# Two graph layers: gated message passing, then per-destination multi-head edge attention

A Trainium2 kernel in raw Bass, and a series of changes to it. Each change is traced through the code, then its result is given.

The kernel handles 25,000 edges in 49 groups of 512 and 50,000 nodes in 49 groups of 1,024 rows. In the edge phase the Pool queue gathers rows of `x` by source into `wide`, PE turns them and multiplies, ACT applies the activations, DVE sums runs of edges with a masked scan, and the Pool queue scatters the sums into `agg_d`. A node phase then normalises each node group and stores `x1` and `out`. An attention phase gathers `x1` by destination into `rows` and by source into `ahead`, which reuses the `node_work` buffer, and scatters the finished rows over `out`. Every engine runs its own program; counted semaphores order them, and each gather or scatter group of four DMAs adds 4 × 16 = 64 to one semaphore of its family.

## The inputs

The reference program's inputs, by name, type and shape:

~~~text
x: float32 [50000, 96]
src: int32 [25000]
dst: int32 [25000]
edge_attr_32: float32 [25000, 32]
edge_attr_96: float32 [25000, 96]
L0_gnn_mW1: float32 [128, 96]
L0_gnn_mb1: float32 [96]
L0_gnn_mW2: float32 [96, 96]
L0_gnn_mb2: float32 [96]
L0_gnn_gW1: float32 [128, 96]
L0_gnn_gb1: float32 [96]
L0_gnn_gW2: float32 [96, 1]
L0_gnn_gb2: float32 [1]
L0_gnn_uW1: float32 [192, 96]
L0_gnn_ub1: float32 [96]
L0_gnn_uW2: float32 [96, 96]
L0_gnn_ub2: float32 [96]
L0_gnn_ln_g: float32 [96]
L0_gnn_ln_b: float32 [96]
L1_gnn_Wq: float32 [96, 96]
L1_gnn_bq: float32 [96]
L1_gnn_Wk: float32 [96, 96]
L1_gnn_bk: float32 [96]
L1_gnn_We: float32 [96, 96]
L1_gnn_be: float32 [96]
L1_gnn_Wv: float32 [96, 96]
L1_gnn_bv: float32 [96]
~~~

## The kernel

This version passes the check below. Parts that the changes do not touch are left out, as marked.

~~~python
from contextlib import ExitStack
import numpy as np
import concourse.bass as bass
from concourse import mybir
P = 128
N, E, D, DE = 50000, 25000, 96, 32
HEADS = 8
HD = D // HEADS
DH = D + HEADS
EJ = 4
EROWS = P * EJ
EGROUPS = -(-E // EROWS)
EFULL = EGROUPS - 1
ETAIL = E - EFULL * EROWS
ETAIL_J, ETAIL_P = ETAIL // P, ETAIL % P
ETILES = EGROUPS * EJ
TQ = 96
TFULL, TTAIL = E // P, E % P
NJ = 8
NROWS = P * NJ
NGROUPS = -(-N // NROWS)
ZJ = 10
ZSTEPS = -(-N // (P * ZJ))
XSLOTS = 4
AHEAD = 24
EDGE_LEAD, LEAD, NODE_PLACES = 8, 22, 16
EA_FROM = (0, 1, 5, 16, 27, 38, EGROUPS)
NEEDS = 4
GTURNS = 4
FAR = 1 << 20
BANK = 512
MAGIC = 0x5F3759DF
EPS = 1e-5
F32 = mybir.dt.float32
I32 = mybir.dt.int32
ALU = mybir.AluOpType
ACT = mybir.ActivationFunctionType
assert TTAIL == ZSTEPS
assert EGROUPS == NGROUPS and 2 * TQ < TFULL < ETILES and ETAIL_P
assert AHEAD > LEAD and NODE_PLACES < AHEAD
def per_slot(i, slots=2):
    return 16 * (i // slots + 1)
def of_group(g, turns=2):
    return 16 * EJ * (g // turns + 1)
def build(nc, x, src, dst, ea32, ea96, mW1, mb1, mW2, mb2, gW1, gb1, gW2, gb2, uW1, ub1, uW2, ub2,
          ln_g, ln_b, Wq, bq, Wk, bk, We, be, Wv, bv, ident_c, heads_c, spare_c, bounds_c, out):
    with ExitStack() as ctx:
        def sb(name, shape, dt=F32):
            return ctx.enter_context(nc.sbuf_tensor(name, shape, dt))
        def sem(name):
            return ctx.enter_context(nc.semaphore(name))
        agg_d = nc.dram_tensor("agg_d", [ZSTEPS * P * ZJ, D], F32).ap()
        x1_d = agg_d[0:N, :]
        cont_d = nc.dram_tensor("cont_d", [1, EGROUPS * EROWS + EJ], F32).ap()
        ident = sb("ident", [P, P])
# ... lines 56 to 66 left out
        zeros = sb("zeros", [P, ZJ * D])
        src_i = sb("src_i", [P, EGROUPS, EJ], I32)
        group_dst = sb("group_dst", [1, EGROUPS + 1])
        starts_ends = sb("starts_ends", [1, 2, NGROUPS])
# ... lines 71 to 79 left out
        wide = sb("wide", [P, EGROUPS * EJ, D + DE])
        rows = wide[:, :, 0:D]
        x_in = sb("x_in", [P, XSLOTS, NJ * D])
        tile_rows = x_in[0:TQ, :, :].rearrange("q s f -> q (s f)").rearrange("q (n h p) -> q n h p", h=3, p=P)
# ... lines 84 to 98 left out
        seg = sb("seg", [DH, 2, EROWS])
        ahead = node_work[:, :, :, :].rearrange("p k s f -> p (k s f)").rearrange("p (r j f) -> p r j f", j=EJ, f=D)
        ea = sb("ea", [P, 2, EJ, D])
        kS, kq, kqe = (t[0:D, :] for t in hidden[0:3])
# ... lines 103 to 110 left out
        ps = ctx.enter_context(nc.psum_tensor("ps", [P, 8, BANK], F32))
        spread_ends, spread_next, spread_cols = ps[0:NGROUPS, 4, 0:NGROUPS], ps[0:EGROUPS, 4, 64:64 + EGROUPS], ps[0:NGROUPS, 4, 128:130]
        counts = ps[0:1, 4, 192:192 + 2 * EGROUPS].rearrange("a (k g) -> a k g", k=2)
        def two_banks(b):
            return ps[:, b:b + 2, 0:EJ * D]
# ... lines 116 to 120 left out
        weights_loaded, index_loaded = sem("weights_loaded"), sem("index_loaded")
        first_loaded, src_loaded, ident_loaded = sem("first_loaded"), sem("src_loaded"), sem("ident_loaded")
        group_loaded = sem("group_loaded")
        src_cast, src_turned, src_made = sem("src_cast"), sem("src_turned"), sem("src_made")
        dst_cast, put_cast, dst_turned = sem("dst_cast"), sem("put_cast"), sem("dst_turned")
        centre_step = sem("centre_step")
        index_made, same_made, cont_stored = sem("index_made"), sem("same_made"), sem("cont_stored")
        needs_step, needs_made, spread, counted = sem("needs_step"), sem("needs_made"), sem("spread"), sem("counted")
        weights_made, zeros_stored = sem("weights_made"), sem("zeros_stored")
        xs_gathered = [sem(f"xs_gathered{t}") for t in range(GTURNS)]
        ea32_loaded = [sem(f"ea32_loaded{k}") for k in range(len(EA_FROM) - 1)]
        ein_turned, einT_copied = sem("ein_turned"), sem("einT_copied")
        hidden_summed, gelu_done = sem("hidden_summed"), sem("gelu_done")
        message_summed, gate_summed = sem("message_summed"), sem("gate_summed")
        tanh_done, gated = sem("tanh_done"), sem("gated")
        mask_loaded = [sem("mask_loaded0"), sem("mask_loaded1")]
        scanned, agg_summed, agg_copied = sem("scanned"), sem("agg_summed"), sem("agg_copied")
        agg_added = [sem("agg_added0"), sem("agg_added1")]
        agg_loaded = [sem("agg_loaded0"), sem("agg_loaded1")]
        x_loaded = [sem(f"x_loaded{s}") for s in range(XSLOTS)]
        x_turned, xT_copied, node_summed = sem("x_turned"), sem("xT_copied"), sem("node_summed")
        x_centred = sem("x_centred")
        node_gelu, update_summed = sem("node_gelu"), sem("update_summed")
        hg_made, xb_made, y_made = sem("hg_made"), sem("xb_made"), sem("y_made")
        stats_step, root_step, norms_ready = sem("stats_step"), sem("root_step"), sem("norms_ready")
        h_measured, y_measured = sem("h_measured"), sem("y_measured")
        x1_made, out_made = sem("x1_made"), sem("out_made")
        x1_stored = [sem("x1_stored0"), sem("x1_stored1")]
        out_stored = [sem("out_stored0"), sem("out_stored1")]
        xd_gathered = [sem(f"xd_gathered{t}") for t in range(3)]
        x1s_gathered = [sem(f"x1s_gathered{t}") for t in range(GTURNS)]
        ea_loaded = [sem("ea_loaded0"), sem("ea_loaded1")]
        cmask_loaded = [sem("cmask_loaded0"), sem("cmask_loaded1")]
        ops_turned, opsT_copied = sem("ops_turned"), sem("opsT_copied")
        k_summed, q_summed, e_summed, v_summed = (sem(n) for n in ("k_summed", "q_summed", "e_summed", "v_summed"))
        k_biased, kq_made, kqe_made = sem("k_biased"), sem("kq_made"), sem("kqe_made")
        heads_summed, clipped, score_made = sem("heads_summed"), sem("clipped"), sem("score_made")
        weighed, cscanned, seg_turned = sem("weighed"), sem("cscanned"), sem("seg_turned")
        z_step, hc_made, yc_made = sem("z_step"), sem("hc_made"), sem("yc_made")
        cstats_step, croot_step, cnorm_ready = sem("cstats_step"), sem("croot_step"), sem("cnorm_ready")
        fin_made = sem("fin_made")
        lnb_placed, folded = sem("lnb_placed"), sem("folded")
        spare_loaded, spare_cast = sem("spare_loaded"), sem("spare_cast")
        out_scattered = [sem(f"out_scattered{t}") for t in range(GTURNS)]
        edge_weights = [(mW1s[:], mW1), (gW1s[:], gW1), (mW2s[0:D, :], mW2), (gW2c[:], gW2), (uW1a[:], uW1[D:2 * D, :])]
        edge_biases = [(mb1s, mb1), (gb1s, gb1)]
        weights = [(heads, heads_c), (uW1x, uW1[0:D, :]), (Wqs, Wq), (Wks, Wk), (Wes, We)]
        biases = [(ub1s, ub1), (bqs, bq), (bks, bk), (bes, be)]
        EDGE_WEIGHTS = 16 * (len(edge_weights) + len(edge_biases) + 2)
        WEIGHTS = 16 * (len(weights) + len(biases) + 6)
        def slot_total(slot):
            return 16 * len(range(slot, NGROUPS, 2))
        def node_rows(t, g):
            at = min(g * NROWS, N - NROWS)
            return t[at:at + NROWS, :].rearrange("(p j) f -> p (j f)", j=NJ)
        block = ctx.enter_context(nc.Block(no_gpsimd_drain=True))
        @block.sync
        def _(sp):
            def tile_load(to, of, base, landed):
                sp.dma_start(to[:, 1, :], of[base + TQ * P:base + 2 * TQ * P].rearrange("(q p) -> q p", p=P)).then_inc(landed, 16)
                sp.dma_start(to[0:TFULL - 2 * TQ, 2, :], of[base + 2 * TQ * P:base + TFULL * P].rearrange("(q p) -> q p", p=P)).then_inc(landed, 16)
                sp.dma_start(to[TFULL - 2 * TQ:TFULL - 2 * TQ + 1, 2, 0:TTAIL - base], of[base + TFULL * P:E].rearrange("(a p) -> a p", a=1)).then_inc(landed, 16)
            for j in range(EJ):
                sp.dma_start(src_i[:, 0, j:j + 1], src[j * P:(j + 1) * P].rearrange("(p a) -> p a", a=1)).then_inc(group_loaded, 16)
            sp.dma_start(src_r[:, 0, :], src[0:TQ * P].rearrange("(q p) -> q p", p=P)).then_inc(first_loaded, 16)
            sp.dma_start(dst_r[:, 0, :], dst[0:TQ * P].rearrange("(q p) -> q p", p=P)).then_inc(index_loaded, 16)
# ... lines 187 to 193 left out
            def edge_attributes(k):
                a, b = EA_FROM[k] * EJ, min(EA_FROM[k + 1] * EJ, TFULL)
                sp.dma_start(wide[:, a:b, D:D + DE], ea32[a * P:b * P, :].rearrange("(j p) f -> p j f", p=P)).then_inc(ea32_loaded[k], 16)
                if EA_FROM[k + 1] == EGROUPS:
                    sp.dma_start(wide[0:ETAIL_P, TFULL, D:D + DE], ea32[TFULL * P:E, :]).then_inc(ea32_loaded[k], 16)
# ... lines 199 to 215 left out
            def update_step(i):
                s = i % 2
                if 5 <= i < NGROUPS + 5:
                    sp.wait_ge(x1_made, i - 4)
                    if i == NGROUPS + 4:
                        sp.wait_ge(x1_stored[s], slot_total(s))
                    sp.dma_start(node_rows(x1_d, i - 5), x1o[:, 1 - s, :]).then_inc(x1_stored[1 - s], 16)
                if 0 <= i + 3 < NGROUPS:
                    if i >= 1:
                        sp.wait_ge(xb_made, i)
                    sp.dma_start(x_in[:, (i + 3) % XSLOTS, :], node_rows(x, i + 3)).then_inc(x_loaded[(i + 3) % XSLOTS], 16)
                if 0 <= i + 2 < NGROUPS:
                    if i >= 0:
                        sp.wait_ge(node_summed, i + 1)
                    landed = [sp.value_load(need_agg[0:1, t, i + 2:i + 3], min_val=16 * EJ, max_val=EJ * slot_total(0)) for t in range(2)]
                    for t in range(2):
                        sp.wait_ge(agg_added[t], landed[t])
# ... lines 233 to 235 left out
                if i >= 6:
                    sp.wait_ge(out_made, i - 5)
                    if i == NGROUPS + 5:
                        sp.wait_ge(out_stored[1 - s], slot_total(1 - s))
                    sp.dma_start(node_rows(out, i - 6), oo[:, s, :]).then_inc(out_stored[s], 16)
            for i in range(-3, NGROUPS + 6):
                update_step(i)
            for g in range(EGROUPS):
                s = g % 2
                if g >= 2:
                    sp.wait_ge(ops_turned, (g - 1) * 3)
                if g == EFULL:
                    sp.dma_start(ea[:, s, 0:ETAIL_J, :], ea96[EFULL * EROWS:TFULL * P, :].rearrange("(j p) f -> p j f", p=P)).then_inc(ea_loaded[s], 16)
                    sp.dma_start(ea[0:ETAIL_P, s, ETAIL_J, :], ea96[TFULL * P:E, :]).then_inc(ea_loaded[s], 16)
                else:
                    sp.dma_start(ea[:, s, :, :], ea96[g * EROWS:(g + 1) * EROWS, :].rearrange("(j p) f -> p j f", p=P)).then_inc(ea_loaded[s], 16)
                if g >= 2:
                    sp.wait_ge(cscanned, g - 1)
                sp.dma_start(mask[:, s, :], cont_d[:, g * EROWS:(g + 1) * EROWS].broadcast_to([DH, EROWS])).then_inc(cmask_loaded[s], 16)
            for t in range(GTURNS):
                sp.wait_ge(out_scattered[t], of_group(EGROUPS - 1 - (EGROUPS - 1 - t) % GTURNS, GTURNS))
        @block.gpsimd
        def _(pool):
            def rows_at(index, g, j):
                return bass.IndirectOffsetOnAxis(ap=index[:, g, j:j + 1], axis=0)
            for g in range(EGROUPS):
                if g == 0:
                    pool.wait_ge(group_loaded, 16 * EJ)
                if g == 1:
                    pool.wait_ge(src_made, 1)
                if g == TQ // EJ:
                    pool.wait_ge(src_made, 2)
                if g >= GTURNS:
                    pool.wait_ge(xs_gathered[g % GTURNS], of_group(g - GTURNS, GTURNS))
                if g >= EDGE_LEAD:
                    pool.wait_ge(einT_copied, g - EDGE_LEAD + 1)
                for j in range(EJ):
                    pool.indirect_dma_start(rows[:, g * EJ + j, :], None, x, rows_at(src_i, g, j)).then_inc(xs_gathered[g % GTURNS], 16)
            pool.wait_ge(index_made, 2)
            pool.wait_ge(zeros_stored, 16 * ZSTEPS)
            for g in range(EGROUPS):
                pool.wait_ge(agg_copied, g + 1)
                if g >= 2:
                    pool.wait_ge(agg_added[g % 2], of_group(g - 2))
                for j in range(EJ):
                    pool.indirect_dma_start(agg_d, rows_at(put_at, g, j), rows[:, g * EJ + j, :], None).then_inc(agg_added[g % 2], 16)
            def needs_from(g):
                ahead_of = min(NEEDS, EGROUPS - g)
                _, values = nc.values_load_multi_w_load_instructions(need_x1[0:1, :, g:g + ahead_of], engines=[mybir.EngineType.Pool], min_val=16, max_val=slot_total(0))
                return [values[k::ahead_of] for k in range(ahead_of)]
            pool.wait_ge(needs_made, 2)
            needs = needs_from(0)
            for g in range(EGROUPS):
                pool.wait_ge(agg_added[g % 2], of_group(g))
                if g >= 3:
                    pool.wait_ge(xd_gathered[g % 3], of_group(g - 3, 3))
                for s in range(2):
                    pool.wait_ge(x1_stored[s], needs[g % NEEDS][s])
                for j in range(EJ):
                    pool.indirect_dma_start(rows[:, g * EJ + j, :], None, x1_d, rows_at(dst_at, g, j)).then_inc(xd_gathered[g % 3], 16)
                    if j == 0 and (g + 1) % NEEDS == 0 and g + 1 < EGROUPS:
                        needs = needs_from(g + 1)
            for s in range(2):
                pool.wait_ge(x1_stored[s], slot_total(s))
            def gather_src(g):
                if g >= GTURNS:
                    pool.wait_ge(x1s_gathered[g % GTURNS], of_group(g - GTURNS, GTURNS))
                if g >= LEAD:
                    pool.wait_ge(ops_turned, 3 * (g - LEAD) + 1)
                for j in range(EJ):
                    pool.indirect_dma_start(ahead[:, g % AHEAD, j, :], None, x1_d, rows_at(src_i, g, j)).then_inc(x1s_gathered[g % GTURNS], 16)
            def scatter_out(g):
                if g >= GTURNS:
                    pool.wait_ge(out_scattered[g % GTURNS], of_group(g - GTURNS, GTURNS))
                pool.wait_ge(fin_made, g + 1)
                for j in range(EJ):
                    pool.indirect_dma_start(out, rows_at(put_at, g, j), rows[:, g * EJ + j, :], None,
                                            bounds_check=N - 1, oob_is_err=False).then_inc(out_scattered[g % GTURNS], 16)
            for g in range(EGROUPS):
                if g == NODE_PLACES:
                    for s in range(2):
                        pool.wait_ge(out_stored[s], slot_total(s))
                gather_src(g)
            for g in range(EGROUPS):
                scatter_out(g)
            for t in range(GTURNS):
                pool.wait_ge(out_scattered[t], of_group(EGROUPS - 1 - (EGROUPS - 1 - t) % GTURNS, GTURNS))
        @block.tensor
        def _(pe):
            def turn(to, of, last=None):
                mmx = pe.transpose(to, of, ident[:, :])
                if last is not None:
                    mmx.then_inc(last, 1)
            def turn_tiles(at, of, parts, last):
                for h in parts:
                    n = min(TQ, ETILES - h * TQ)
                    m = pe.transpose(at[:, h * TQ:h * TQ + n], of[0:n, h, :], ident[0:n, 0:n])
                m.then_inc(last, 1)
# ... lines 334 to 350 left out
            pe.wait_ge(weights_made, 4)
            pe.transpose(ps[0:D, 3, 0:D + 1], mW2s[:, :], ident[0:D + 1, 0:D + 1]).then_inc(folded, 1)
            pe.wait_ge(folded, 2)
            pe.matmul(ps[0:D + 1, 2, 0:D], mW2T[:, :], uW1a[:, :], start=True, stop=True).then_inc(folded, 1)
            pe.wait_ge(folded, 4)
            def edge_step(i):
                s = i % 2
                if 0 <= i < EGROUPS:
                    pe.wait_ge(einT_copied, i + 1)
                    pe.matmul(ps[0:D, 2, :], mW1s[:, :], einT[:, s, :], start=True, stop=True).then_inc(hidden_summed, 1)
                    pe.matmul(ps[0:D, 3, :], gW1s[:, :], einT[:, s, :], start=True, stop=True).then_inc(hidden_summed, 1)
                if i + 1 < EGROUPS:
                    pe.wait_ge(xs_gathered[(i + 1) % GTURNS], of_group(i + 1, GTURNS))
                    if i + 1 in EA_FROM:
                        k = EA_FROM.index(i + 1)
                        pe.wait_ge(ea32_loaded[k], 16 if EA_FROM[k + 1] < EGROUPS else 32)
                    for j in range(EJ):
                        turn(ps[:, 1 - s, j * P:(j + 1) * P], wide[:, (i + 1) * EJ + j, :], ein_turned if j == EJ - 1 else None)
                if 0 <= i < EGROUPS:
                    pe.wait_ge(gelu_done, i * 2 + 1)
                    if i >= 1:
                        pe.wait_ge(scanned, i)
                    if i == 0:
                        pe.wait_ge(needs_step, 9)
                    pe.matmul(ps[0:D, 4, :], mU[:, :], gm1[:, :], start=True, stop=True).then_inc(message_summed, 1)
                    pe.wait_ge(gelu_done, i * 2 + 2)
                    if i == 0:
                        pe.wait_ge(index_made, 2)
# ... lines 379 to 388 left out
            pe.wait_ge(weights_made, 7)
            pe.wait_ge(einT_copied, EGROUPS)
            pe.wait_ge(gelu_done, 2 * EGROUPS)
            pe.wait_ge(scanned, EGROUPS)
            pe.wait_ge(tanh_done, EGROUPS)
            pe.wait_ge(agg_copied, EGROUPS)
            pe.wait_ge(lnb_placed, 2)
            def update_step(i):
                s, t = i % 2, (i + 1) % XSLOTS
                if i + 1 < NGROUPS:
                    pe.wait_ge(x_loaded[t], per_slot(i + 1, XSLOTS))
                    for j in range(NJ):
                        turn(ps[0:D, j // 4, (j % 4) * P:(j % 4 + 1) * P], x_in[:, t, j * D:(j + 1) * D],
                             x_turned if j == NJ - 1 else None)
                if i >= 0:
                    pe.wait_ge(node_gelu, i + 1)
                    for j in range(NJ):
                        m = pe.matmul(ps[:, 4 + 2 * s + j // 4, (j % 4) * D:(j % 4 + 1) * D],
                                      nT[:, s, j * P:(j + 1) * P], uW2s[:, :], start=False, stop=j % 4 == 3)
                    m.then_inc(update_summed, 1)
                if i + 1 < NGROUPS:
                    pe.wait_ge(agg_loaded[1 - s], per_slot(i + 1))
                    for j in range(NJ):
                        pe.matmul(ps[0:D, 2 + j // 4, (j % 4) * P:(j % 4 + 1) * P], agg_in[:, 1 - s, j * D:(j + 1) * D],
                                  ident[:, :], start=j % 4 == 0, stop=False, is_transpose=True)
                    pe.wait_ge(xT_copied, i + 2)
                    for b in range(2):
                        m = pe.matmul(ps[0:D, 2 + b, :], uW1x[:, :], xT[:, b, :], start=False, stop=True)
                    m.then_inc(node_summed, 1)
                    if i >= 1:
                        pe.wait_ge(hg_made, i)
                    for j in range(NJ):
                        m = pe.matmul(ps[:, 4 + 2 * (1 - s) + j // 4, (j % 4) * D:(j % 4 + 1) * D],
                                      xT[:, j // 4, (j % 4) * P:(j % 4 + 1) * P], centre[:, :], start=j % 4 == 0, stop=False)
                    m.then_inc(x_centred, 1)
            for i in range(-1, NGROUPS):
                update_step(i)
            pe.wait_ge(node_gelu, NGROUPS)
            pe.wait_ge(hg_made, NGROUPS)
            def sum_heads(i):
                if 0 <= i < EGROUPS:
                    pe.wait_ge(kqe_made, i + 1)
                    pe.matmul(ps[0:DH, 5, :], heads[:, :], kqe[:, :], start=True, stop=True).then_inc(heads_summed, 1)
            def attend_step(i):
# ... lines 433 to 442 left out
                        pe.wait_ge(cscanned, i)
                    pe.matmul(ps[0:DH, 6, :], Wvs[:, :], xsT, start=True, stop=True).then_inc(v_summed, 1)
                if i >= 1:
                    pe.wait_ge(cscanned, i)
                    for j in range(EJ):
                        m = pe.transpose(ps[:, 7, j * DH:(j + 1) * DH], seg[:, 1 - s, j * P:(j + 1) * P], ident[0:DH, 0:DH])
                    m.then_inc(seg_turned, 1)
                if i + 1 < EGROUPS:
                    n = i + 1
                    pe.wait_ge(x1s_gathered[n % GTURNS], of_group(n, GTURNS))
                    for j in range(EJ):
                        turn(ps[0:D, 0, j * P:(j + 1) * P], ahead[:, n % AHEAD, j, :], ops_turned if j == EJ - 1 else None)
                    sum_heads(i)
                    pe.wait_ge(xd_gathered[n % 3], of_group(n, 3))
                    for j in range(EJ):
                        turn(ps[0:D, 1, j * P:(j + 1) * P], rows[:, n * EJ + j, :], ops_turned if j == EJ - 1 else None)
                    pe.wait_ge(ea_loaded[n % 2], per_slot(n) + (0 if n < EFULL else 16))
                    for j in range(EJ):
                        turn(ps[0:D, 2, j * P:(j + 1) * P], ea[:, n % 2, j, :], ops_turned if j == EJ - 1 else None)
                else:
                    sum_heads(i)
            for i in range(-1, EGROUPS + 1):
                attend_step(i)
        @block.scalar
        def _(act):
# ... lines 468 to 489 left out
            def edge_step(i):
                s = i % 2
                if i >= 0:
                    act.wait_ge(hidden_summed, i * 2 + 1)
                    act.activation(gm[:, :], ps[0:D, 2, :], ACT.Gelu, bias=mb1s[:, 0:1]).then_inc(gelu_done, 1)
                    act.wait_ge(hidden_summed, i * 2 + 2)
                    act.activation(gg[:, :], ps[0:D, 3, :], ACT.Gelu, bias=gb1s[:, 0:1]).then_inc(gelu_done, 1)
                if i + 1 < EGROUPS:
                    act.wait_ge(ein_turned, i + 2)
                    act.activation(einT[:, 1 - s, :], ps[:, 1 - s, :], ACT.Copy).then_inc(einT_copied, 1)
                if i >= 0:
                    act.wait_ge(gate_summed, i + 1)
# ... lines 502 to 505 left out
            def update_step(i):
# ... lines 507 to 510 left out
                if i >= 4:
                    act.wait_ge(norms_ready, i)
                if 4 <= i < NGROUPS + 4:
                    if i >= 6:
# ... lines 515 to 520 left out
                def output(a, b):
                    if i >= 5:
                        for j in range(a, b):
                            o = act.activation(oo[:, 1 - s, j * D:(j + 1) * D], x1o[:, 1 - s, j * D:(j + 1) * D], ACT.Identity,
                                               scale=nscale[:, k, 2, j:j + 1])
                        if b == NJ:
                            o.then_inc(out_made, 1)
# ... lines 528 to 538 left out
            def attend_step(i):
# ... lines 540 to 549 left out
                if i + 1 < EGROUPS:
                    for b in range(3):
                        act.wait_ge(ops_turned, i * 3 + 4 + b)
                        act.activation(opT[1 - s][b], ps[0:D, b, :], ACT.Copy).then_inc(opsT_copied, 1)
                if 0 <= i < EGROUPS:
                    act.wait_ge(clipped, i + 1)
                    act.activation(score[:, :], clip[:, :], ACT.Exp).then_inc(score_made, 1)
            for t in range(2):
                act.wait_ge(x1_stored[t], slot_total(t))
            for i in range(-1, EGROUPS + 3):
                attend_step(i)
        @block.vector
        def _(dve):
# ... lines 563 to 575 left out
            dve.wait_ge(src_turned, 1)
            dve.tensor_copy(flat(src_i)[:, EJ:TQ], ps[:, 7, EJ:TQ]).then_inc(src_made, 1)
            dve.wait_ge(src_loaded, 48)
            dve.wait_ge(pads_set, 3)
# ... lines 580 to 587 left out
            dve.wait_ge(src_turned, 2)
            dve.tensor_copy(flat(src_i)[:, TQ:ETILES], ps[:, 7, TQ:ETILES]).then_inc(src_made, 1)
            dve.wait_ge(dst_turned, 1)
            dve.tensor_scalar(flat(dst_at), ps[:, 6, 0:ETILES], float(N - 1), None, ALU.min).then_inc(index_made, 1)
# ... lines 592 to 616 left out
            def centre_update():
                dve.wait_ge(weights_loaded, WEIGHTS)
                dve.tensor_scalar(centre[:, :], ident[0:D, 0:D], -1.0 / D, None, ALU.add).then_inc(weights_made, 1)
                dve.tensor_reduce(uW2m[:, 0:1], uW2s[:, :], mybir.AxisListType.X, ALU.add).then_inc(centre_step, 1)
                dve.wait_ge(centre_step, 1)
                dve.tensor_scalar(uW2m[:, 1:2], uW2m[:, 0:1], 1.0 / D, None, ALU.mult).then_inc(centre_step, 1)
                dve.wait_ge(centre_step, 2)
                dve.tensor_scalar(uW2s[:, :], uW2s[:, :], uW2m[:, 1:2], None, ALU.subtract).then_inc(weights_made, 1)
# ... lines 625 to 629 left out
            def edge_step(i):
                s = i % 2
                if i < EGROUPS:
# ... lines 633 to 635 left out
                    dve.wait_ge(mask_loaded[s], per_slot(i))
                    before = seg[0:D, 1 - s, EROWS - 1:EROWS] if i >= 1 else 0.0
                    dve.tensor_tensor_scan(seg[0:D, s, :], mask[0:D, s, :], ps[0:D, 4, :], before, ALU.mult, ALU.add).then_inc(scanned, 1)
                if i >= 1:
                    dve.wait_ge(agg_summed, i)
                    dve.tensor_copy(rows[:, (i - 1) * EJ:i * EJ, :],
                                    ps[:, 6 + (1 - s), 0:EJ * D].rearrange("p (j f) -> p j f", j=EJ)).then_inc(agg_copied, 1)
                if i == 3:
# ... lines 644 to 651 left out
            def rows_of(t, s):
                return t[:, s, :].rearrange("p (j f) -> p j f", j=NJ)
            def norm_op(k, apart, squares, var, with_eps, guess, half, done, base, root=None):
                gi, vi = guess.bitcast(I32), with_eps.bitcast(I32)
                dve.wait_ge(done, base + k)
                if k == 0:
                    ins = dve.scalar_tensor_tensor(apart, apart, 0.25, apart, ALU.mult, ALU.mult)
                elif k == 1:
                    ins = dve.scalar_tensor_tensor(var[0], squares, 1.0 / D, apart, ALU.mult, ALU.add)
                elif k == 2:
                    ins = dve.tensor_scalar(with_eps, var[1], EPS, None, ALU.add)
                elif k == 3:
                    ins = dve.tensor_scalar(gi, vi, 1, None, ALU.arith_shift_right)
                elif k == 4:
                    ins = dve.tensor_scalar(gi, gi, -1, MAGIC, ALU.mult, ALU.add)
                elif k % 3 == 2:
                    ins = dve.scalar_tensor_tensor(half, guess, -0.5, guess, ALU.mult, ALU.mult)
                elif k % 3 == 0:
                    ins = dve.tensor_tensor(half, half, with_eps, ALU.mult)
                else:
                    ins = dve.scalar_tensor_tensor(guess if root is None else root, half, 1.5, guess, ALU.add, ALU.mult)
                ins.then_inc(done, 1)
            for t, value in ((bn, 1.0), (nv, 1.0), (mdif, 0.0), (sqs, 1.0), (mean, 0.0)):
                dve.memset(t[:], value).then_inc(stats_step, 1)
            dve.wait_ge(stats_step, 5)
            NORM_OPS = 14
            NSTEPS = NORM_OPS + 5
            def root_base(i):
                return i * NSTEPS + 1
            dve.memset(nroot[:, :, :], 1.0).then_inc(root_step, 1)
            def update_step(i):
                s = i % 2
                def norm(k):
                    root = None
                    if k == NORM_OPS - 1:
                        if i >= NGROUPS + 2:
                            dve.wait_ge(x1_made, i - 4)
                            dve.wait_ge(out_made, i - 5)
                        root = nscale[:, s, :, :]
                    norm_op(k, mdif[:, :, :], sqs[:, :, :], (nv[:, 0:2, :], nv[:, :, :]), nvar[:, :, :],
                            nroot[:, :, :], nhalf[:, :, :], root_step, root_base(i), root)
                if i < NGROUPS:
                    dve.wait_ge(update_summed, i + 1)
                    if i >= 1:
                        dve.wait_ge(root_step, root_base(i) - 1)
                    for j in range(NJ):
                        at = (j % 4) * D
                        b = dve.bn_stats(bn[:, 0, j, :], ps[:, 4 + 2 * s + j // 4, at:at + D])
                        if j == NJ - 1:
                            b.then_inc(h_measured, 1)
                        norm(j)
                draining = i >= NGROUPS
                with_y = 2 <= i < NGROUPS + 2
                halves = lambda t: t[:, s, :].rearrange("p (b j f) -> p b j f", b=2, f=D)
                if with_y:
                    dve.wait_ge(norms_ready, i)
                    if i >= 4:
                        dve.wait_ge(x1_made, i - 3)
                for j in range(NJ):
                    if with_y:
                        at = slice(j * D, (j + 1) * D)
                        b = dve.scalar_tensor_tensor(y[:, s, at], hg[:, s, at], nscale[:, 1 - s, 0, j:j + 1], xb[:, s, at], ALU.mult, ALU.add)
                        if j == NJ - 1:
                            b.then_inc(y_made, 1)
                    if draining:
                        norm(j)
                    elif j in (2, 5):
                        norm(NJ + j // 3)
                if i < NGROUPS:
                    if with_y:
                        dve.wait_ge(y_made, i - 1)
                    dve.tensor_tensor(rows_of(xb, s), x_in[:, i % XSLOTS, :].rearrange("p (j f) -> p j f", j=NJ), lnbb[s], ALU.add).then_inc(xb_made, 1)
                    dve.tensor_tensor(halves(hg), two_banks(4 + 2 * s).rearrange("p b (j f) -> p b j f", f=D), lng4, ALU.mult).then_inc(hg_made, 1)
                if not draining:
                    norm(NJ + 2)
                done = root_base(i) + NORM_OPS
                def scales(k):
                    if k == 0:
                        dve.wait_ge(root_step, done)
                        dve.scalar_tensor_tensor(nshift[:, s, :], mean[:, 0, :], -1.0, nscale[:, s, 1, :], ALU.mult, ALU.mult).then_inc(norms_ready, 1)
                        dve.tensor_tensor(nv[:, 2, :], nv[:, 1, :], nscale[:, s, 1, :], ALU.mult).then_inc(root_step, 1)
                    else:
                        dve.wait_ge(root_step, done + 1)
                        dve.tensor_tensor(nv[:, 2, :], nv[:, 2, :], nscale[:, s, 1, :], ALU.mult).then_inc(root_step, 1)
                if with_y:
                    dve.wait_ge(y_made, i - 1)
                for j in range(NJ):
                    if with_y:
                        b = dve.bn_stats(bn[:, 1, j, :], y[:, s, j * D:(j + 1) * D])
                        if j == NJ - 1:
                            b.then_inc(y_measured, 1)
                    if draining:
                        norm(NJ + j) if j < 6 else scales(j - 6)
                    elif j < 3:
                        norm(NJ + 3 + j)
                    elif j < 5:
                        scales(j - 3)
                if with_y:
                    dve.wait_ge(y_measured, i - 1)
                else:
                    if i < NGROUPS:
                        dve.wait_ge(h_measured, i + 1)
                    dve.wait_ge(root_step, done + 2)
                dve.tensor_tensor(mdif[:, :, :], bn[:, :, :, 1], bn[:, :, :, 4], ALU.subtract).then_inc(root_step, 1)
                dve.tensor_tensor(sqs[:, :, :], bn[:, :, :, 2], bn[:, :, :, 5], ALU.add).then_inc(root_step, 1)
                dve.wait_ge(root_step, done + 3)
                dve.scalar_tensor_tensor(mean[:, 0, :], mdif[:, 1, :], -0.5, bn[:, 1, :, 1], ALU.mult, ALU.add).then_inc(root_step, 1)
            for i in range(NGROUPS + 4):
                update_step(i)
            def attend_step(i):
                s = i % 2
                def norm(k):
                    if 2 <= i < EGROUPS + 2:
                        norm_op(k, cdif[:, :], csqs[:, :], (cv[:, :], cv[:, :]), cvar[:, :], croot[:, :],
                                chalf[:, :], croot_step, i * 18 - 33)
# ... lines 767 to 807 left out
                if with_mean:
                    dve.wait_ge(hc_made, i)
                    if i >= 3:
                        dve.wait_ge(fin_made, i - 2)
                    dve.tensor_tensor(yc[:, 1 - s, :, :], back[:, :, 0:D], rows[:, (i - 1) * EJ:i * EJ, :], ALU.add).then_inc(yc_made, 1)
                norm(8)
                for j in range(EJ):
# ... lines 815 to 824 left out
                if with_edges:
                    dve.wait_ge(weighed, i + 1)
                    dve.wait_ge(cmask_loaded[s], per_slot(i))
                    before = seg[:, 1 - s, EROWS - 1:EROWS] if i >= 1 else 0.0
                    dve.tensor_tensor_scan(seg[:, s, :], mask[:, s, :], ps[0:DH, 6, :], before, ALU.mult, ALU.add).then_inc(cscanned, 1)
                if with_norm:
# ... lines 831 to 838 left out
_ORDER = ["x", "src", "dst", "edge_attr_32", "edge_attr_96"] + [
    f"L0_gnn_{n}" for n in ("mW1", "mb1", "mW2", "mb2", "gW1", "gb1", "gW2", "gb2", "uW1", "ub1", "uW2", "ub2", "ln_g", "ln_b")] + [
    f"L1_gnn_{n}" for n in ("Wq", "bq", "Wk", "bk", "We", "be", "Wv", "bv")]
def shape_constants():
    heads = np.zeros((D, DH), np.float32)
    for f in range(D):
        heads[f, f // HD * HD:(f // HD + 1) * HD] = HD ** -0.5
        heads[f, D + f // HD] = HD ** -0.5
    p, g, j = np.ogrid[0:P, 0:EGROUPS, 0:EJ]
    spare = (N + (g % 2) * EROWS + p + P * j).astype(np.int32)
    starts = np.minimum(np.arange(NGROUPS) * NROWS, N - NROWS)
    bounds = np.stack([starts + NROWS, starts])[None].astype(np.int32)
    return {"ident_c": np.eye(P, dtype=np.float32), "heads_c": heads, "spare_c": spare, "bounds_c": bounds}
def kernel(**inputs):
    import concourse.bacc as bacc
    from concourse.bass_utils import run_bass_kernel_spmd
    nc = bacc.Bacc("TRN2", target_bir_lowering=False, num_devices=1)
    arrays = {f"in_{n}": np.ascontiguousarray(inputs[n]) for n in _ORDER} | shape_constants()
    args = [nc.dram_tensor(n, a.shape, mybir.dt.from_np(a.dtype), kind="ExternalInput").ap() for n, a in arrays.items()]
    out = nc.dram_tensor("out", [N, D], F32, kind="ExternalOutput").ap()
    build(nc, *args, out)
    return run_bass_kernel_spmd(nc, [arrays], core_ids=[0]).results[0]["out"]
~~~

## The check

Each version is built for the chip and then run in the instruction-level simulator with its race detector on. The run must end, and the outputs must be finite and agree with the reference within bounds. A version can fail by a data race (a PSUM bank conflict among them), a semaphore race, a deadlock, NaN or inf, wrong values, a read of memory that it has not written, or a refusal by the build. The simulator fills memory that was never written with NaN and refuses most reads of bytes that still belong to an earlier tile.

## Change 1, to the kernel above

~~~diff
--- before.py
+++ after.py
@@ -360,7 +360,7 @@
                     pe.matmul(ps[0:D, 2, :], mW1s[:, :], einT[:, s, :], start=True, stop=True).then_inc(hidden_summed, 1)
                     pe.matmul(ps[0:D, 3, :], gW1s[:, :], einT[:, s, :], start=True, stop=True).then_inc(hidden_summed, 1)
                 if i + 1 < EGROUPS:
-                    pe.wait_ge(xs_gathered[(i + 1) % GTURNS], of_group(i + 1, GTURNS))
+                    pe.wait_ge(xs_gathered[1 - s], of_group(i + 1))
                     if i + 1 in EA_FROM:
                         k = EA_FROM.index(i + 1)
                         pe.wait_ge(ea32_loaded[k], 16 if EA_FROM[k + 1] < EGROUPS else 32)
@@ -449,7 +449,7 @@
                     m.then_inc(seg_turned, 1)
                 if i + 1 < EGROUPS:
                     n = i + 1
-                    pe.wait_ge(x1s_gathered[n % GTURNS], of_group(n, GTURNS))
+                    pe.wait_ge(x1s_gathered[n % 2], of_group(n))
                     for j in range(EJ):
                         turn(ps[0:D, 0, j * P:(j + 1) * P], ahead[:, n % AHEAD, j, :], ops_turned if j == EJ - 1 else None)
                     sum_heads(i)
~~~

PE's two gather waits now use two-turn indices and counts, `of_group(i + 1)` and `of_group(n)`, while the Pool queue's increments keep `GTURNS` turns. Two things are to be checked: whether `xs_gathered[1 - s]` can reach `of_group(i + 1)` given the Pool queue's own wait on `einT_copied`, and whether `x1s_gathered[n % 2]` at `of_group(n)` means that group `n` has landed in `ahead`.

The Pool queue adds groups 0, 4, 8, 12, 16 to `xs_gathered[0]`, 64 each. PE asks for 64 × (n // 2 + 1) for group n = `i + 1`, so an even n needs group 2n. The Trainium skill (DMA: Bandwidth & Descriptors) states that an increment lands after every earlier write of its engine, and that a DMA issued from the Pool queue gets one from each of the 16 engines, so the waits before n = 8 are safe, and from n = 2 on too strict. At n = 8 PE needs 320, the fifth addition, from group 16.

The Pool queue holds group 16 on `einT_copied` at 16 - 8 + 1 = 9. With groups 0, 4, 8 and 12 the semaphore stands at 256. PE has turned groups 0 to 7, so ACT has made eight copies; its ninth waits for `ein_turned` at 9. That increment belongs to PE's turn of group 8, behind PE's wait. The circle PE, Pool, ACT, PE is closed.

In the attention phase `x1s_gathered[n % 2]` at `of_group(n)` likewise asks for group 2n when n is even. At n = 22 that is group 44, held on `ops_turned` at 67 while PE has given 66. This second circle lies behind the edge phase, which stops first.

Verdict: it deadlocks.

Result: the version deadlocked.

~~~text
DeadlockException: Deadlock detected!
simulate(): machine quiescent with 26 timeline(s) still parked — deadlock:
  core 0 I-10529: parked on SemWait { wait: SyncWait { sync_type: semaphore, id: 134, ant_name: Some("ein_turned"), wait_mode: sem_ge_imm, wait_value: Some(9), wait_reg: None }, receive_overhead_ns: 8 }
  core 0 I-10531: parked on DeviceAcquire { device: Engine { engine: Activation, component: WAIT_STAGE }, role: OTHER, parts: DeviceParts { mask: 65535, mode: 0 } }
  core 0 I-10533: parked on DeviceAcquire { device: Engine { engine: Activation, component: WAIT_STAGE }, role: OTHER, parts: DeviceParts { mask: 65535, mode: 0 } }
  core 0 I-10535: parked on DeviceAcquire { device: Engine { engine: Activation, component: WAIT_STAGE }, role: OTHER, parts: DeviceParts { mask: 65535, mode: 0 } }
[cut]
~~~

## Change 2, to the kernel above

~~~diff
--- before.py
+++ after.py
@@ -23,7 +23,7 @@
 ZSTEPS = -(-N // (P * ZJ))
 XSLOTS = 4
 AHEAD = 24
-EDGE_LEAD, LEAD, NODE_PLACES = 8, 22, 16
+EDGE_LEAD, LEAD, LEAD_LATER, BEHIND = 8, 4, 2, 7
 EA_FROM = (0, 1, 5, 16, 27, 38, EGROUPS)
 NEEDS = 4
 GTURNS = 4
@@ -37,7 +37,7 @@
 ACT = mybir.ActivationFunctionType
 assert TTAIL == ZSTEPS
 assert EGROUPS == NGROUPS and 2 * TQ < TFULL < ETILES and ETAIL_P
-assert AHEAD > LEAD and NODE_PLACES < AHEAD
+assert BEHIND > LEAD and AHEAD > LEAD
 def per_slot(i, slots=2):
     return 16 * (i // slots + 1)
 def of_group(g, turns=2):
@@ -300,8 +300,9 @@
             def gather_src(g):
                 if g >= GTURNS:
                     pool.wait_ge(x1s_gathered[g % GTURNS], of_group(g - GTURNS, GTURNS))
-                if g >= LEAD:
-                    pool.wait_ge(ops_turned, 3 * (g - LEAD) + 1)
+                lead = LEAD if g < 2 * BEHIND else LEAD_LATER
+                if g >= lead:
+                    pool.wait_ge(ops_turned, 3 * (g - lead) + 1)
                 for j in range(EJ):
                     pool.indirect_dma_start(ahead[:, g % AHEAD, j, :], None, x1_d, rows_at(src_i, g, j)).then_inc(x1s_gathered[g % GTURNS], 16)
             def scatter_out(g):
@@ -311,13 +312,14 @@
                 for j in range(EJ):
                     pool.indirect_dma_start(out, rows_at(put_at, g, j), rows[:, g * EJ + j, :], None,
                                             bounds_check=N - 1, oob_is_err=False).then_inc(out_scattered[g % GTURNS], 16)
-            for g in range(EGROUPS):
-                if g == NODE_PLACES:
+            for g in range(EGROUPS + BEHIND):
+                if g < EGROUPS:
+                    gather_src(g)
+                if g == BEHIND:
                     for s in range(2):
                         pool.wait_ge(out_stored[s], slot_total(s))
-                gather_src(g)
-            for g in range(EGROUPS):
-                scatter_out(g)
+                if g >= BEHIND:
+                    scatter_out(g - BEHIND)
             for t in range(GTURNS):
                 pool.wait_ge(out_scattered[t], of_group(EGROUPS - 1 - (EGROUPS - 1 - t) % GTURNS, GTURNS))
         @block.tensor
~~~

The Pool queue now interleaves `gather_src` with `scatter_out` seven groups behind, shortens the gather lead, and waits on `out_stored` at `g == BEHIND`. Two things are to be checked: whether the `ahead` places written before the `out_stored` wait are clear of `node_work` data still in use, and whether the waits on `fin_made` and `ops_turned` can always be met in the interleaved order.

After both `x1_stored` totals the new loop runs `gather_src(0)` to `gather_src(7)` before the `out_stored` wait, so it writes places 0 to 7 of `ahead`. The kernel above, which passes the check, writes places 0 to 15 between these same two waits, so no further `node_work` bytes are touched early. Places 8 to 23 and `scatter_out(0)` stand behind `out_stored`. A place comes round after 24 groups, and the `ops_turned` wait covers the turn of group `g - 4` or `g - 2`, past `g - 24`.

`gather_src(g)` waits for the first turn of group `g - 4`, from g = 14 of group `g - 2`; both were gathered earlier on this queue. `scatter_out(g - BEHIND)` waits for `fin_made` at g - 6. In DVE step i, `dve.wait_ge(fin_made, i - 2)` stands before the scan that brings `cscanned` to i + 1, and PE step i + 1 waits for that count before it asks for group i + 2. So `fin_made` at k precedes the turn of group k + 4 and rests on groups up to k + 3. For k = g - 6 that is g - 3, already gathered.

Verdict: it passes the check.

Result: the version passed the check.

## Change 3, on top of change 2

~~~diff
--- before.py
+++ after.py
@@ -23,10 +23,9 @@
 ZSTEPS = -(-N // (P * ZJ))
 XSLOTS = 4
 AHEAD = 24
-EDGE_LEAD, LEAD, LEAD_LATER, BEHIND = 8, 4, 2, 7
+EDGE_LEAD, LEAD, BEHIND = 8, 4, 7
 EA_FROM = (0, 1, 5, 16, 27, 38, EGROUPS)
 NEEDS = 4
-GTURNS = 4
 FAR = 1 << 20
 BANK = 512
 MAGIC = 0x5F3759DF
@@ -127,7 +126,7 @@
         index_made, same_made, cont_stored = sem("index_made"), sem("same_made"), sem("cont_stored")
         needs_step, needs_made, spread, counted = sem("needs_step"), sem("needs_made"), sem("spread"), sem("counted")
         weights_made, zeros_stored = sem("weights_made"), sem("zeros_stored")
-        xs_gathered = [sem(f"xs_gathered{t}") for t in range(GTURNS)]
+        xs_gathered = [sem("xs_gathered0"), sem("xs_gathered1")]
         ea32_loaded = [sem(f"ea32_loaded{k}") for k in range(len(EA_FROM) - 1)]
         ein_turned, einT_copied = sem("ein_turned"), sem("einT_copied")
         hidden_summed, gelu_done = sem("hidden_summed"), sem("gelu_done")
@@ -148,7 +147,7 @@
         x1_stored = [sem("x1_stored0"), sem("x1_stored1")]
         out_stored = [sem("out_stored0"), sem("out_stored1")]
         xd_gathered = [sem(f"xd_gathered{t}") for t in range(3)]
-        x1s_gathered = [sem(f"x1s_gathered{t}") for t in range(GTURNS)]
+        x1s_gathered = [sem("x1s_gathered0"), sem("x1s_gathered1")]
         ea_loaded = [sem("ea_loaded0"), sem("ea_loaded1")]
         cmask_loaded = [sem("cmask_loaded0"), sem("cmask_loaded1")]
         ops_turned, opsT_copied = sem("ops_turned"), sem("opsT_copied")
@@ -161,7 +160,7 @@
         fin_made = sem("fin_made")
         lnb_placed, folded = sem("lnb_placed"), sem("folded")
         spare_loaded, spare_cast = sem("spare_loaded"), sem("spare_cast")
-        out_scattered = [sem(f"out_scattered{t}") for t in range(GTURNS)]
+        out_scattered = [sem("out_scattered0"), sem("out_scattered1")]
         edge_weights = [(mW1s[:], mW1), (gW1s[:], gW1), (mW2s[0:D, :], mW2), (gW2c[:], gW2), (uW1a[:], uW1[D:2 * D, :])]
         edge_biases = [(mb1s, mb1), (gb1s, gb1)]
         weights = [(heads, heads_c), (uW1x, uW1[0:D, :]), (Wqs, Wq), (Wks, Wk), (Wes, We)]
@@ -252,8 +251,8 @@
                 if g >= 2:
                     sp.wait_ge(cscanned, g - 1)
                 sp.dma_start(mask[:, s, :], cont_d[:, g * EROWS:(g + 1) * EROWS].broadcast_to([DH, EROWS])).then_inc(cmask_loaded[s], 16)
-            for t in range(GTURNS):
-                sp.wait_ge(out_scattered[t], of_group(EGROUPS - 1 - (EGROUPS - 1 - t) % GTURNS, GTURNS))
+            for t in range(2):
+                sp.wait_ge(out_scattered[t], EJ * slot_total(t))
         @block.gpsimd
         def _(pool):
             def rows_at(index, g, j):
@@ -265,12 +264,12 @@
                     pool.wait_ge(src_made, 1)
                 if g == TQ // EJ:
                     pool.wait_ge(src_made, 2)
-                if g >= GTURNS:
-                    pool.wait_ge(xs_gathered[g % GTURNS], of_group(g - GTURNS, GTURNS))
+                if g >= 2:
+                    pool.wait_ge(xs_gathered[g % 2], of_group(g - 2))
                 if g >= EDGE_LEAD:
                     pool.wait_ge(einT_copied, g - EDGE_LEAD + 1)
                 for j in range(EJ):
-                    pool.indirect_dma_start(rows[:, g * EJ + j, :], None, x, rows_at(src_i, g, j)).then_inc(xs_gathered[g % GTURNS], 16)
+                    pool.indirect_dma_start(rows[:, g * EJ + j, :], None, x, rows_at(src_i, g, j)).then_inc(xs_gathered[g % 2], 16)
             pool.wait_ge(index_made, 2)
             pool.wait_ge(zeros_stored, 16 * ZSTEPS)
             for g in range(EGROUPS):
@@ -298,20 +297,19 @@
             for s in range(2):
                 pool.wait_ge(x1_stored[s], slot_total(s))
             def gather_src(g):
-                if g >= GTURNS:
-                    pool.wait_ge(x1s_gathered[g % GTURNS], of_group(g - GTURNS, GTURNS))
-                lead = LEAD if g < 2 * BEHIND else LEAD_LATER
-                if g >= lead:
-                    pool.wait_ge(ops_turned, 3 * (g - lead) + 1)
+                if g >= 2:
+                    pool.wait_ge(x1s_gathered[g % 2], of_group(g - 2))
+                if g >= LEAD:
+                    pool.wait_ge(ops_turned, 3 * (g - LEAD) + 1)
                 for j in range(EJ):
-                    pool.indirect_dma_start(ahead[:, g % AHEAD, j, :], None, x1_d, rows_at(src_i, g, j)).then_inc(x1s_gathered[g % GTURNS], 16)
+                    pool.indirect_dma_start(ahead[:, g % AHEAD, j, :], None, x1_d, rows_at(src_i, g, j)).then_inc(x1s_gathered[g % 2], 16)
             def scatter_out(g):
-                if g >= GTURNS:
-                    pool.wait_ge(out_scattered[g % GTURNS], of_group(g - GTURNS, GTURNS))
+                if g >= 2:
+                    pool.wait_ge(out_scattered[g % 2], of_group(g - 2))
                 pool.wait_ge(fin_made, g + 1)
                 for j in range(EJ):
                     pool.indirect_dma_start(out, rows_at(put_at, g, j), rows[:, g * EJ + j, :], None,
-                                            bounds_check=N - 1, oob_is_err=False).then_inc(out_scattered[g % GTURNS], 16)
+                                            bounds_check=N - 1, oob_is_err=False).then_inc(out_scattered[g % 2], 16)
             for g in range(EGROUPS + BEHIND):
                 if g < EGROUPS:
                     gather_src(g)
@@ -320,8 +318,8 @@
                         pool.wait_ge(out_stored[s], slot_total(s))
                 if g >= BEHIND:
                     scatter_out(g - BEHIND)
-            for t in range(GTURNS):
-                pool.wait_ge(out_scattered[t], of_group(EGROUPS - 1 - (EGROUPS - 1 - t) % GTURNS, GTURNS))
+            for t in range(2):
+                pool.wait_ge(out_scattered[t], EJ * slot_total(t))
         @block.tensor
         def _(pe):
             def turn(to, of, last=None):
@@ -362,7 +360,7 @@
                     pe.matmul(ps[0:D, 2, :], mW1s[:, :], einT[:, s, :], start=True, stop=True).then_inc(hidden_summed, 1)
                     pe.matmul(ps[0:D, 3, :], gW1s[:, :], einT[:, s, :], start=True, stop=True).then_inc(hidden_summed, 1)
                 if i + 1 < EGROUPS:
-                    pe.wait_ge(xs_gathered[(i + 1) % GTURNS], of_group(i + 1, GTURNS))
+                    pe.wait_ge(xs_gathered[1 - s], of_group(i + 1))
                     if i + 1 in EA_FROM:
                         k = EA_FROM.index(i + 1)
                         pe.wait_ge(ea32_loaded[k], 16 if EA_FROM[k + 1] < EGROUPS else 32)
@@ -451,7 +449,7 @@
                     m.then_inc(seg_turned, 1)
                 if i + 1 < EGROUPS:
                     n = i + 1
-                    pe.wait_ge(x1s_gathered[n % GTURNS], of_group(n, GTURNS))
+                    pe.wait_ge(x1s_gathered[n % 2], of_group(n))
                     for j in range(EJ):
                         turn(ps[0:D, 0, j * P:(j + 1) * P], ahead[:, n % AHEAD, j, :], ops_turned if j == EJ - 1 else None)
                     sum_heads(i)
~~~

Three semaphore families, `xs_gathered`, `x1s_gathered` and `out_scattered`, go from four semaphores to two, and the gather lead becomes a constant `LEAD`. Two things are to be checked: whether each semaphore has at most one group's increments in flight, so that a count of `of_group` identifies that group, and whether the closing waits for `EJ * slot_total(t)` equal the full totals of `out_scattered[t]`.

Group g of the `x` gathers adds 4 × 16 = 64 to `xs_gathered[g % 2]`. From g = 2 the Pool queue first waits on that semaphore for `of_group(g - 2)` = 64 × (g // 2), which is everything the earlier groups of that parity add. Group g therefore starts with nothing else in flight there, and 64 × (g // 2 + 1) needs all four of its DMAs. `gather_src` and `scatter_out` carry the same pair of lines. PE asks `xs_gathered[1 - s]`, whose index is (i + 1) % 2, also at i = -1 where `s` is 1, and `x1s_gathered[n % 2]`, each at its own group's full count. `LEAD` makes `gather_src(g)` wait for the first turn of group g - 4, which this queue gathered earlier; the place being written last held group g - 24, turned before that.

`slot_total(0)` is 16 × 25 = 400 and `slot_total(1)` is 16 × 24 = 384, so the closing waits ask for 1,600 and 1,536. The 25 even groups add 25 × 64 = 1,600 to `out_scattered[0]`, and the 24 odd groups add 1,536 to `out_scattered[1]`. Both waits cover every scatter exactly.

Verdict: it passes the check.

Result: the version passed the check.

## Change 4, on top of change 3

~~~diff
--- before.py
+++ after.py
@@ -684,8 +684,9 @@
                 def norm(k):
                     root = None
                     if k == NORM_OPS - 1:
-                        if i >= NGROUPS + 2:
+                        if i >= 5:
                             dve.wait_ge(x1_made, i - 4)
+                        if i >= 6:
                             dve.wait_ge(out_made, i - 5)
                         root = nscale[:, s, :, :]
                     norm_op(k, mdif[:, :, :], sqs[:, :, :], (nv[:, 0:2, :], nv[:, :, :]), nvar[:, :, :],
@@ -707,6 +708,8 @@
                     dve.wait_ge(norms_ready, i)
                     if i >= 4:
                         dve.wait_ge(x1_made, i - 3)
+                    dve.wait_ge(hg_made, i - 1)
+                    dve.wait_ge(xb_made, i - 1)
                 for j in range(NJ):
                     if with_y:
                         at = slice(j * D, (j + 1) * D)
@@ -746,14 +749,14 @@
                         norm(NJ + 3 + j)
                     elif j < 5:
                         scales(j - 3)
+                if i < NGROUPS:
+                    dve.wait_ge(h_measured, i + 1)
                 if with_y:
                     dve.wait_ge(y_measured, i - 1)
-                else:
-                    if i < NGROUPS:
-                        dve.wait_ge(h_measured, i + 1)
-                    dve.wait_ge(root_step, done + 2)
+                dve.wait_ge(root_step, done + 2)
                 dve.tensor_tensor(mdif[:, :, :], bn[:, :, :, 1], bn[:, :, :, 4], ALU.subtract).then_inc(root_step, 1)
                 dve.tensor_tensor(sqs[:, :, :], bn[:, :, :, 2], bn[:, :, :, 5], ALU.add).then_inc(root_step, 1)
+                dve.wait_ge(norms_ready, i + 1)
                 dve.wait_ge(root_step, done + 3)
                 dve.scalar_tensor_tensor(mean[:, 0, :], mdif[:, 1, :], -0.5, bn[:, 1, :, 1], ALU.mult, ALU.add).then_inc(root_step, 1)
             for i in range(NGROUPS + 4):
~~~

DVE's `update_step` gains or widens waits on `x1_made`, `out_made`, `hg_made`, `xb_made`, `h_measured`, `root_step` and `norms_ready`. Two things are to be checked: whether ACT can reach the awaited counts of `x1_made` and `out_made` without needing anything later in the same DVE step, and whether `norms_ready` and `root_step` reach `i + 1` and `done + 2` by their waits in every step, draining included.

In DVE step i, `with_y` waits for `x1_made` at i - 3 when 4 <= i < 51, and `norm(13)` is issued later, in the step's last `for j` loop. The new wait at i - 4 asks less than is already held. `out_made` at i - 5 is the `output` of ACT step i - 1 for group i - 6, which reads one of two `x1o` slots. Group i - 4 goes into that same slot, so ACT issues it behind that read. The Trainium skill (PSUM — Partial Sum Buffer) states that ScalarE's queue is strict FIFO, so `x1_made` at i - 3 covers `out_made` at i - 5. From i = 51 both waits stood there before.

Fourteen `norm` ops bring `root_step` to `done`, and `scales(0)` and `scales(1)` bring it to `done + 2`; `scales(0)` also brings `norms_ready` to i + 1. Ordinary steps issue 8 + 2 + 1 + 3 norms with scales at j = 3 and 4; draining steps issue 8 + 6 with scales at j = 6 and 7. All stand before the waits. `hg_made` and `xb_made` at i - 1 come from step i - 2, and `h_measured` at i + 1 from this step's first loop.

Verdict: it passes the check.

Result: the version passed the check.

## Change 5, on top of change 3

~~~diff
--- before.py
+++ after.py
@@ -23,7 +23,7 @@
 ZSTEPS = -(-N // (P * ZJ))
 XSLOTS = 4
 AHEAD = 24
-EDGE_LEAD, LEAD, BEHIND = 8, 4, 7
+LEAD, BEHIND = 4, 7
 EA_FROM = (0, 1, 5, 16, 27, 38, EGROUPS)
 NEEDS = 4
 FAR = 1 << 20
@@ -266,8 +266,8 @@
                     pool.wait_ge(src_made, 2)
                 if g >= 2:
                     pool.wait_ge(xs_gathered[g % 2], of_group(g - 2))
-                if g >= EDGE_LEAD:
-                    pool.wait_ge(einT_copied, g - EDGE_LEAD + 1)
+                if g >= LEAD:
+                    pool.wait_ge(einT_copied, g - LEAD + 1)
                 for j in range(EJ):
                     pool.indirect_dma_start(rows[:, g * EJ + j, :], None, x, rows_at(src_i, g, j)).then_inc(xs_gathered[g % 2], 16)
             pool.wait_ge(index_made, 2)
@@ -357,6 +357,8 @@
                 s = i % 2
                 if 0 <= i < EGROUPS:
                     pe.wait_ge(einT_copied, i + 1)
+                    if i >= 1:
+                        pe.wait_ge(gelu_done, i * 2)
                     pe.matmul(ps[0:D, 2, :], mW1s[:, :], einT[:, s, :], start=True, stop=True).then_inc(hidden_summed, 1)
                     pe.matmul(ps[0:D, 3, :], gW1s[:, :], einT[:, s, :], start=True, stop=True).then_inc(hidden_summed, 1)
                 if i + 1 < EGROUPS:
~~~

The gathers of `x` now lead by `LEAD`, four groups, instead of `EDGE_LEAD`, eight, and PE waits for `gelu_done` at `i * 2` before its hidden matmuls. Two things are to be checked: whether the Pool queue's wait for `einT_copied` at `g - LEAD + 1` can be met before PE needs group `g`, and whether `gelu_done` reaches `i * 2` without depending on those matmuls.

The Pool queue holds group g, from g = 4, until `einT_copied` reaches g - 3, which counts the copies of groups 0 to g - 4. ACT copies group g - 4 in its edge step g - 5, once PE has turned it. PE turns it in its own `edge_step(g - 5)`, where the gather wait is for group g - 4, already issued four groups earlier on the Pool queue. PE asks for group g only in `edge_step(g - 1)`, four steps on. So the count is reached from gathers that precede group g, and the shorter lead holds no group that its own wait needs. The wait on `xs_gathered[g % 2]` still lets one group per semaphore be in flight.

`gelu_done` gets two increments per ACT edge step, so 2i is the second activation of group i - 1. ACT's waits for it are on `hidden_summed` up to 2i, given by PE's matmuls in `edge_step(i - 1)`, not by those of step i. In that earlier step PE already waits for `gelu_done` at (i - 1) * 2 + 2 = 2i before its later matmuls. The new wait asks for a count that PE's program has already seen.

Verdict: it passes the check.

Result: the version passed the check.
